# A change to a kernel

A Trainium2 kernel in Tile for eight cores. Each change is traced through the code before it is run; then its result is given, and at the end why.

## The inputs

From the reference program:

~~~python
kernel_name = 'mk_seq_preln_d1_jaxref_r4_345135'
~~~

The reference program's inputs, by name, type and shape, before any split over the cores:

~~~text
L0_attn_x: bfloat16 [1, 2048, 512]
L0_attn_ln1_g: bfloat16 [512]
L0_attn_ln1_b: bfloat16 [512]
L0_attn_ln2_g: bfloat16 [512]
L0_attn_ln2_b: bfloat16 [512]
L0_attn_tm_g: bfloat16 [512]
L0_attn_tm_b: bfloat16 [512]
L0_attn_time_decay: bfloat16 [512]
L0_attn_time_first: bfloat16 [512]
L0_attn_Wk: bfloat16 [512, 512]
L0_attn_Wv: bfloat16 [512, 512]
L0_attn_Wr: bfloat16 [512, 512]
L0_attn_Wo: bfloat16 [512, 512]
L0_attn_bo: bfloat16 [512]
L0_attn_cm_g: bfloat16 [512]
L0_attn_cm_b: bfloat16 [512]
L0_attn_Wck: bfloat16 [512, 2048]
L0_attn_Wcv: bfloat16 [2048, 512]
L0_attn_Wcr: bfloat16 [512, 512]
L0_ffn_gate_w: bfloat16 [512, 32]
L0_ffn_e_bias: bfloat16 [32]
L0_ffn_Wu: bfloat16 [32, 512, 256]
L0_ffn_Wd: bfloat16 [32, 256, 512]
L0_ffn_Wsu: bfloat16 [512, 1024]
L0_ffn_Wsd: bfloat16 [1024, 512]
~~~

## The kernel

This version passes the check below.

~~~python
import concourse.bass as bass
import concourse.tile as tile
from concourse import mybir
from concourse.replica_groups import get_cc_xor_peer_info
BF = mybir.dt.bfloat16
F32 = mybir.dt.float32
I32 = mybir.dt.int32
U32 = mybir.dt.uint32
AF = mybir.ActivationFunctionType
OP = mybir.AluOpType
AX = mybir.AxisListType
GROUPS = [list(range(8))]
def input_shard_spec():
    return {"L0_attn_x": (None, ("core_a", "core_b", "hbm"), None)}
def kernel(tc, ins, outs):
    nc = tc.nc
    ins = {k.replace("L0_attn_", "").replace("L0_ffn_", ""): v for k, v in ins.items()}
    out = outs[0]
    with tc.sbuf_pool(name="wts", bufs=1) as W, tc.sbuf_pool(name="act", bufs=1) as A, tc.sbuf_pool(
        name="exp", bufs=9
    ) as E, tc.sbuf_pool(name="tmp", bufs=2) as M, tc.psum_pool(name="ps", bufs=1) as PS, tc.tile_pool(name="hop", bufs=1, space=bass.MemoryType.DRAM) as D:
        ET = mybir.EngineType
        with tc.manual_schedule(engines={ET.PE, ET.DVE, ET.Activation, ET.Pool}):
            def gate(ins_list, after):
                for d in ins_list:
                    tc.add_manual_dep(
                        d.ins,
                        after.ins.name,
                        mybir.DependencyInfo(mybir.DependencyClass.Sync, mybir.DependencyReason.DATA),
                        reason="keep the DMA queues short around an exchange",
                    )
            x = A.tile([128, 2, 512], BF, name="x")
            xsrc = ins["x"][0].rearrange("(p t) n -> p t n", t=2)
            vb = W.tile([128, 6, 4], BF, name="vb")
            vec = W.tile([128, 4, 4], F32, name="vec")
            vecc = W.tile([128, 2, 4], F32, name="vecc")
            vec_names = ["time_decay", "tm_g", "tm_b", "time_first", "cm_g", "cm_b"]
            def bvec(name, eng, n=512):
                v = W.tile([128, n], BF, name="b_" + name)
                return v, eng.dma_start(out=v[:], in_=ins[name][None, :].broadcast_to([128, n]))
            def wload(name, kk, n, pat="(p k) n -> p k n", pieces=1):
                w = W.tile([128, kk, n], BF, name="w_" + name)
                src = ins[name].rearrange(pat, k=kk)
                ds = []
                for i in range(pieces):
                    s = slice(i * kk // pieces, (i + 1) * kk // pieces)
                    ds.append(nc.sync.dma_start(out=w[:, s, :], in_=src[:, s, :]))
                return w, ds
            nc.sync.dma_start(out=x[:, 0, :], in_=xsrc[:, 0, :])
            for i in range(6):
                nc.scalar.dma_start(out=vb[:, i, :], in_=ins[vec_names[i]].rearrange("(p k) -> p k", k=4))
            nc.sync.dma_start(out=x[:, 1, :], in_=xsrc[:, 1, :])
            g1, _ = bvec("ln1_g", nc.sync)
            b1, _ = bvec("ln1_b", nc.sync)
            wv, _ = wload("Wv", 4, 512)
            wr, _ = wload("Wr", 4, 512)
            wo, _ = wload("Wo", 4, 512)
            mhalf = W.tile([128, 1], F32, name="mhalf")
            nc.vector.memset(mhalf[:], -0.5)
            tab = W.tile([128, 1], F32, name="tab")
            nc.scalar.activation(out=tab[:], in_=mhalf[:], func=AF.Exp)
            bo = W.tile([128, 512], BF, name="bo")
            nc.vector.memset(bo[:], 0.0)
            nc.sync.dma_start(out=bo[0:1, :], in_=ins["bo"][None, :])
            g2, _ = bvec("ln2_g", nc.sync)
            b2, _ = bvec("ln2_b", nc.sync)
            wcr, _ = wload("Wcr", 4, 512)
            wck, d_ck = wload("Wck", 4, 2048, pieces=2)
            wcv, d_cv = wload("Wcv", 16, 512, pat="(k p) n -> p k n", pieces=2)
            gw, d_gw = wload("gate_w", 4, 32)
            ebias, d_eb = bvec("e_bias", nc.sync, 32)
            wsu, d_su = wload("Wsu", 4, 1024)
            wsd, d_sd = wload("Wsd", 8, 512, pat="(k p) n -> p k n")
            gate2 = d_ck[1:] + d_cv + d_gw + [d_eb] + d_su + d_sd
            warm = W.tile([128, 512], BF, name="warm")
            nc.vector.memset(warm[:], 0.0)
            ones = W.tile([128, 128], BF, name="ones")
            nc.vector.memset(ones[:], 1.0)
            hal1 = A.tile([128, 9, 4], F32, name="hal1")
            hal2 = A.tile([128, 9, 4], F32, name="hal2")
            nc.vector.memset(hal1[:], 0.0)
            nc.vector.memset(hal2[:], 0.0)
            vev = A.tile([128, 8, 8], F32, name="vev")
            pid = nc.vector.partition_id()
            tl_i = W.tile([128, 256], I32, name="tl_i")
            nc.gpsimd.iota(tl_i[:], pattern=[[-1, 2], [-2, 128]], base=255, channel_multiplier=0)
            cf_i = W.tile([128, 8], I32, name="cf_i")
            nc.gpsimd.iota(cf_i[:], pattern=[[-256, 8]], base=7 * 256, channel_multiplier=0)
            ident = W.tile([128, 128], F32, name="ident")
            nc.gpsimd.memset(ident[:], 0.0)
            nc.gpsimd.affine_select(
                out=ident[:], in_=ident[:], compare_op=OP.not_equal, fill=1.0, base=0, pattern=[[-1, 128]], channel_multiplier=1
            )
            iot_i = W.tile([128, 32], I32, name="iot_i")
            nc.gpsimd.iota(iot_i[:], pattern=[[1, 32]], base=0, channel_multiplier=0)
            iot = W.tile([128, 32], F32, name="iot")
            nc.gpsimd.tensor_copy(out=iot[:], in_=iot_i[:])
            identb = W.tile([128, 128], BF, name="identb")
            nc.gpsimd.tensor_copy(out=identb[:], in_=ident[:])
            def late_consts():
                nc.gpsimd.tensor_copy(out=vecc[:], in_=vb[:, 4:6, :])
                tri = W.tile([128, 128], BF, name="tri")
                nc.gpsimd.memset(tri[:], 1.0)
                nc.gpsimd.affine_select(
                    out=tri[:], in_=tri[:], compare_op=OP.is_ge, fill=0.0, base=0, pattern=[[1, 128]], channel_multiplier=-1
                )
                io_i = W.tile([128, 256], I32, name="tl_i")
                nc.gpsimd.iota(io_i[:], pattern=[[1, 256]], base=1, channel_multiplier=0)
                slots = W.tile([128, 256], BF, name="slots")
                nc.gpsimd.tensor_copy(out=slots[:], in_=io_i[:])
                return tri, slots
            wps = PS.tile([128, 512], F32, name="acc0")
            def keep_warm(n, dst=None):
                for i in range(n):
                    nc.tensor.matmul(wps[:] if dst is None else dst[i % len(dst)], warm[:, 0:128], warm[:], start=True, stop=True)
            init_y = [PS.tile([128, 512], F32, name=f"yT{i}") for i in range(2)]
            init_c = PS.tile([128, 512], F32, name="cbb")
            def stats(src, eps, nm):
                st = M.tile([128, 6], F32, name="st" + nm)
                mv = M.tile([128, 2], F32, name="mv" + nm)
                nc.vector.bn_stats(out=st[:], in_=src)
                nc.vector.bn_aggr(out=mv[:], in_=st[:])
                n = len(eps)
                ve = M.tile([128, n], F32, name="ve" + nm)
                rs = M.tile([128, n], F32, name="rs" + nm)
                for i, (sc, ep) in enumerate(eps):
                    nc.vector.tensor_scalar(
                        out=ve[:, i : i + 1], in0=mv[:, 1:2], scalar1=sc, scalar2=ep, op0=OP.mult, op1=OP.add
                    )
                nc.gpsimd.tensor_tensor(out=rs[:], in0=ve[:], in1=mhalf[:].broadcast_to([128, n]), op=OP.pow)
                return mv, rs
            def normalize(dst, src, mv, rs):
                nc.vector.tensor_scalar(out=dst, in0=src, scalar1=mv[:, 0:1], scalar2=rs, op0=OP.subtract, op1=OP.mult)
            def transpose(src, wide):
                ps = [
                    PS.tile([128, 2, 128], F32, name=f"yT{i}") if wide else PS.tile([128, 2, 128], F32, name="mm", bufs=3)
                    for i in range(2)
                ]
                tp = [ps[k // 2][:, k % 2, :] for k in range(4)]
                for k in range(4):
                    nc.tensor.transpose(tp[k], src[:, k::4], ident[:])
                return ps, tp
            def affine_cols(dst, src, g, b):
                for k in range(4):
                    if k < 2:
                        nc.scalar.activation(
                            out=dst[:, k, :], in_=src[k], func=AF.Identity, scale=g[:, k : k + 1], bias=b[:, k : k + 1]
                        )
                    else:
                        nc.vector.tensor_scalar(
                            out=dst[:, k, :], in0=src[k], scalar1=g[:, k : k + 1], scalar2=b[:, k : k + 1], op0=OP.mult, op1=OP.add
                        )
            def broadcast(dst, src):
                with tc.collective(replica_groups=GROUPS, shared_outs=[dst], sems=1) as cc:
                    (recv,) = cc.sems
                    inc = cc.remote_dma_broadcast_einops(dst, src, remote_sem=recv, repeat="R p f -> S p R f")
                    cc.wait_inc(recv, inc, acquire=[dst])
            def alternate(*gens):
                gens = list(gens)
                while gens:
                    for g in list(gens):
                        try:
                            next(g)
                        except StopIteration:
                            gens.remove(g)
            a = [A.tile([128, 512], F32, name=f"a{t}") for t in range(2)]
            xlnT = [A.tile([128, 4, 132], F32, name=f"xlnT{t}") for t in range(2)]
            xhi = [A.tile([128, 4, 128], BF, name=f"xhi{t}") for t in range(2)]
            xlo = [A.tile([128, 4, 128], BF, name=f"xlo{t}") for t in range(2)]
            last1 = A.tile([128, 4], F32, name="last1")
            td, tmg, tmb, tf = [vec[:, i, :] for i in range(4)]
            cmg, cmb = vecc[:, 0, :], vecc[:, 1, :]
            decT = W.tile([128, 4, 256], F32, name="decT")
            fac = W.tile([128, 8, 4], F32, name="fac")
            omtf = W.tile([128, 4], F32, name="omtf")
            st0 = [None, None]
            def ln1(t):
                mv, rs = st0[t] = stats(x[:, t, :], [(1.0 + 1e-12, 1e-17), (1.0, 1e-5)], "0")
                yield
                t0 = M.tile([128, 512], F32, name="af")
                nc.vector.scalar_tensor_tensor(
                    out=t0[:], in0=x[:, t, :], scalar=mv[:, 0:1], in1=g1[:], op0=OP.subtract, op1=OP.mult
                )
                if t == 1:
                    nc.gpsimd.tensor_copy(out=vec[:, 0, :], in_=vb[:, 0, :])
                    nc.gpsimd.tensor_copy(out=vec[:, 1:4, :], in_=vb[:, 1:4, :])
                    nc.gpsimd.tensor_scalar(out=omtf[:], in0=tf, scalar1=-1.0, scalar2=1.0, op0=OP.mult, op1=OP.add)
                    for h in range(4):
                        nc.scalar.activation(out=decT[:, h, :], in_=tl_i[:], func=AF.Exp, scale=td[:, h : h + 1])
                    for h in range(4):
                        nc.scalar.activation(out=fac[:, :, h], in_=cf_i[:], func=AF.Exp, scale=td[:, h : h + 1])
                yield
                x1 = M.tile([128, 512], F32, name="big")
                nc.vector.scalar_tensor_tensor(out=x1[:], in0=t0[:], scalar=rs[:, 0:1], in1=b1[:], op0=OP.mult, op1=OP.add)
                mv1, rs1 = stats(x1[:], [(1.0, 1e-12)], "1")
                yield
                xn = M.tile([128, 512], F32, name="xn")
                normalize(xn[:], x1[:], mv1, rs1[:])
                _, tp = transpose(xn, t == 1)
                keep_warm(2)
                yield
                affine_cols(xlnT[t][:, :, 1:129], tp, tmg, tmb)
                if t == 1:
                    nc.vector.tensor_copy(out=last1[:], in_=xlnT[1][:, :, 128])
                nc.vector.tensor_copy(out=xhi[t][:], in_=xlnT[t][:, :, 1:129])
                nc.vector.tensor_sub(out=xlo[t][:], in0=xlnT[t][:, :, 1:129], in1=xhi[t][:])
            keep_warm(2, [y_[:] for y_ in init_y])
            keep_warm(1, [init_c[:]])
            keep_warm(25)
            alternate(ln1(0), ln1(1))
            broadcast(hal1[:, 1:9, :], last1[:])
            def mm_tok(ps, hi, lo, w, off=0):
                n = 0
                for src in (hi, lo):
                    for k in range(4):
                        nc.tensor.matmul(ps[:], src[:, k, off : off + 128], w[:, k, :], start=n == 0, stop=n == 7)
                        n += 1
            mhi = [A.tile([128, 4, 128], BF, name=f"mhi{t}") for t in range(2)]
            mlo = [A.tile([128, 4, 128], BF, name=f"mlo{t}") for t in range(2)]
            r = [A.tile([128, 512], F32, name=f"r{t}") for t in range(2)]
            vpart = A.tile([128, 2, 4], F32, name="vpart")
            def mix_self(t):
                mt = A.tile([128, 4, 128], F32, name=f"hgT{t}")
                m = [mt[:, k, :] for k in range(4)]
                for k in range(4):
                    nc.scalar.activation(out=m[k], in_=xlnT[t][:, k, 1:129], func=AF.Copy, scale=tf[:, k : k + 1])
                return m
            def mix(t, m):
                mixT = M.tile([128, 4, 128], F32, name="mixT")
                prev = xlnT[0][:, :, 1:129] if t == 1 else xlnT[1][:, :, 0:128]
                for k in range(4):
                    nc.vector.scalar_tensor_tensor(
                        out=mixT[:, k, :], in0=prev[:, k, :], scalar=omtf[:, k : k + 1], in1=m[k], op0=OP.mult, op1=OP.add
                    )
                nc.scalar.activation(out=mhi[t][:], in_=mixT[:], func=AF.Copy)
                return mixT
            def mixlo(t, mixT):
                nc.vector.tensor_sub(out=mlo[t][:], in0=mixT[:], in1=mhi[t][:])
            def vmm(t):
                ps = PS.tile([128, 4, 128], F32, name="mm", bufs=3)
                for h in range(4):
                    n = 0
                    for src in (xhi[t], xlo[t]):
                        for k in range(4):
                            nc.tensor.matmul(ps[:, h, :], wv[:, k, h::4], src[:, k, :], start=n == 0, stop=n == 7)
                            n += 1
                return ps
            def vred(t, ps):
                for h in range(4):
                    junk = M.tile([128, 128], F32, name="junk")
                    nc.vector.scalar_tensor_tensor(
                        out=junk[:],
                        in0=ps[:, h, :],
                        scalar=1.0,
                        in1=decT[:, h, t * 128 : (t + 1) * 128],
                        op0=OP.mult,
                        op1=OP.mult,
                        accum_out=vpart[:, t, h : h + 1],
                    )
            def rmm(t):
                ps = PS.tile([128, 512], F32, name="mm", bufs=3)
                mm_tok(ps, mhi[t], mlo[t], wr)
                return ps
            def rsig(t, ps):
                nc.scalar.activation(out=r[t][:], in_=ps[:], func=AF.Sigmoid)
            vps0 = vmm(0)
            vps1 = vmm(1)
            mself1 = mix_self(1)
            mself0 = mix_self(0)
            vred(0, vps0)
            m1 = mix(1, mself1)
            vred(1, vps1)
            broadcast(vev[:], vpart[:].rearrange("p t h -> p (t h)"))
            tri, slots = late_consts()
            mixlo(1, m1)
            keep_warm(2)
            r1ps = rmm(1)
            nc.vector.tensor_copy(out=xlnT[1][:, :, 0], in_=hal1[:, bass.ds(pid, 1), :].rearrange("p o k -> p (o k)"))
            m0 = mix(0, mself0)
            mixlo(0, m0)
            rsig(1, r1ps)
            keep_warm(2)
            vo = PS.tile([128, 512], F32, name="yT0")
            nc.tensor.matmul(vo[:], ones[:], bo[:], start=True, stop=False)
            r0ps = rmm(0)
            rsig(0, r0ps)
            for t in range(2):
                nc.gpsimd.tensor_scalar(
                    out=a[t][:], in0=x[:, t, :], scalar1=st0[t][0][:, 0:1], scalar2=st0[t][1][:, 1:2], op0=OP.subtract, op1=OP.mult
                )
            vsc = A.tile([128, 8, 2, 4], F32, name="vsc")
            vev4 = vev[:].rearrange("p c (t h) -> p c t h", t=2)
            g_vev = nc.vector.tensor_mul(out=vsc[:], in0=vev4, in1=fac[:, :, None, :].broadcast_to([128, 8, 2, 4]))
            gate(gate2, g_vev)
            vmix = A.tile([128, 4], F32, name="vmix")
            nc.vector.tensor_reduce(out=vmix[:], in_=vsc[:].rearrange("p c t h -> p h (c t)"), op=OP.add, axis=AX.X)
            vB = A.tile([128, 2, 4], BF, name="vB")
            nc.vector.tensor_copy(out=vB[:, 0], in_=vmix[:])
            nc.vector.tensor_sub(out=vB[:, 1], in0=vmix[:], in1=vB[:, 0])
            for j in range(2):
                for h in range(4):
                    nc.tensor.matmul(
                        vo[:], vB[:, j, h : h + 1].broadcast_to([128, 128]), wo[:, h, :], start=False, stop=j == 1 and h == 3
                    )
            xx2 = x2 = [A.tile([128, 512], F32, name=f"x2{t}") for t in range(2)]
            chi = [A.tile([128, 4, 132], BF, name=f"chi{t}") for t in range(2)]
            clo = [A.tile([128, 4, 132], BF, name=f"clo{t}") for t in range(2)]
            rc = [A.tile([128, 512], F32, name=f"r{t}") for t in range(2)]
            khi = [A.tile([128, 16, 128], BF, name=f"khi{t}") for t in range(2)]
            klo = [A.tile([128, 16, 128], BF, name=f"klo{t}") for t in range(2)]
            last2 = A.tile([128, 4], F32, name="last2")
            def rcmm(t):
                ps = PS.tile([128, 512], F32, name="mm", bufs=3)
                mm_tok(ps, chi[t], clo[t], wcr, off=2)
                nc.scalar.activation(out=rc[t][:], in_=ps[:], func=AF.Sigmoid)
            def ln2(t):
                nc.vector.tensor_mul(out=r[t][:], in0=r[t][:], in1=vo[:])
                if t == 1:
                    yield
                nc.vector.tensor_add(out=x2[t][:], in0=r[t][:], in1=a[t][:])
                yield
                mv2, rs2 = stats(x2[t][:], [(1.0, 1e-12)], "2")
                yield
                t0 = M.tile([128, 512], F32, name="af")
                nc.vector.scalar_tensor_tensor(
                    out=t0[:], in0=x2[t][:], scalar=mv2[:, 0:1], in1=g2[:], op0=OP.subtract, op1=OP.mult
                )
                c1 = M.tile([128, 512], F32, name="big")
                nc.vector.scalar_tensor_tensor(out=c1[:], in0=t0[:], scalar=rs2[:], in1=b2[:], op0=OP.mult, op1=OP.add)
                mv3, rs3 = stats(c1[:], [(1.0, 1e-12)], "3")
                yield
                cn = M.tile([128, 512], F32, name="xn")
                normalize(cn[:], c1[:], mv3, rs3[:])
                if t == 1:
                    yield
                _, tp = transpose(cn, t == 1)
                if t == 0:
                    keep_warm(2)
                yield
                xcT = M.tile([128, 4, 128], F32, name="mixT")
                affine_cols(xcT, tp, cmg, cmb)
                if t == 1:
                    nc.vector.tensor_copy(out=last2[:], in_=xcT[:, :, 127])
                nc.vector.tensor_copy(out=chi[t][:, :, 2:130], in_=xcT[:])
                nc.vector.tensor_sub(out=clo[t][:, :, 2:130], in0=xcT[:], in1=chi[t][:, :, 2:130])
                yield
            def kcmm(src, off):
                for ig in range(4):
                    ps = PS.tile([128, 512], F32, name="mm", bufs=3)
                    for j in range(4):
                        ii = ig * 4 + j
                        n = 0
                        for s in (chi[src], clo[src]):
                            for k in range(4):
                                nc.tensor.matmul(
                                    ps[:, j * 128 : (j + 1) * 128],
                                    wck[:, k, ii * 128 : (ii + 1) * 128],
                                    s[:, k, off : off + 128],
                                    start=n == 0,
                                    stop=n == 7,
                                )
                                n += 1
                    rl = M.tile([128, 512], F32, name="af")
                    nc.scalar.activation(out=rl[:], in_=ps[:], func=AF.Relu)
                    sq = M.tile([128, 512], F32, name="big")
                    nc.vector.tensor_mul(out=sq[:], in0=rl[:], in1=rl[:])
                    sl = slice(ig * 4, ig * 4 + 4)
                    sq4 = sq[:].rearrange("p (i t) -> p i t", i=4)
                    nc.scalar.activation(out=khi[src][:, sl, :], in_=sq4, func=AF.Copy)
                    nc.vector.tensor_sub(out=klo[src][:, sl, :], in0=sq4, in1=khi[src][:, sl, :])
                    yield
            def vcmm(src, nm, part, ps=None, n=8):
                if ps is None:
                    ps = PS.tile([128, 512], F32, name=nm)
                for ii in range(part * n, part * n + n):
                    for s, kk in enumerate((khi[src], klo[src])):
                        nc.tensor.matmul(ps[:], kk[:, ii, :], wcv[:, ii, :], start=ii == 0 and s == 0, stop=ii == 15 and s == 1)
                return ps
            keep_warm(28)
            l0, l1 = ln2(0), ln2(1)
            for step in (l0, l0, l0, l1, l0, l1, l1, l0):
                next(step)
            rcmm(0)
            next(l1)
            next(l1)
            k0 = kcmm(0, 2)
            next(k0)
            next(k0)
            next(l1)
            next(l1)
            for t in range(2):
                nc.gpsimd.tensor_add(out=xx2[t][:], in0=x2[t][:], in1=x[:, t, :])
            broadcast(hal2[:, 1:9, :], last2[:])
            hsel = A.tile([128, 4], F32, name="hsel")
            g_hal2 = nc.gpsimd.tensor_copy(out=hal2[:, 0, :], in_=hal2[:, 0, :])
            next(k0)
            next(k0)
            rcmm(1)
            vc1 = vcmm(0, "acc1", 0)
            nc.vector.tensor_copy(out=hsel[:], in_=hal2[:, bass.ds(pid, 1), :].rearrange("p o k -> p (o k)"))
            nc.vector.tensor_copy(out=chi[1][:, :, 1], in_=hsel[:])
            nc.vector.tensor_sub(out=clo[1][:, :, 1], in0=hsel[:], in1=chi[1][:, :, 1])
            vcmm(0, "acc1", 1, vc1)
            X1 = [A.tile([128, 512], F32, name=f"a{t}") for t in range(2)]
            hhi = A.tile([128, 4, 2, 128], BF, name="hhi")
            hlo = A.tile([128, 4, 2, 128], BF, name="hlo")
            hb_y = W.tile([128, 4, 512], BF, name="decT")
            hb = hb_y[:, 0:2, :]
            ysb = hb_y[:, 2:4, :].rearrange("p a (b c) -> p (a b) c", b=2)
            S = A.tile([128, 2, 4, 256], BF, name="khi0")
            ST = A.tile([128, 4, 4, 128], BF, name="klo0")
            hgT = [A.tile([128, 4, 256], BF, name=f"hgT{i}") for i in range(2)]
            scb = A.tile([128, 4, 128], BF, name="xlo0")
            nc.gpsimd.memset(scb[:], 0.0)
            cbg = A.tile([128, 4, 512], BF, name="khi1")[:, :, 0:256]
            memb = A.tile([128, 2, 4], BF, name="memb")
            cnt_i = A.tile([128, 4], I32, name="cnt_i")
            def topk_eq(src, kk, n, nm):
                mx = M.tile([128, 8], F32, name="mx8" + nm)
                ix = M.tile([128, 8], U32, name="ix8" + nm)
                eq = M.tile([128, kk, n], F32, name="eq" + nm)
                nc.vector.max(out=mx[:], in_=src)
                nc.vector.max_index(out=ix[:], in_max=mx[:], in_values=src)
                nc.vector.tensor_tensor(
                    out=eq[:],
                    in0=iot_i[:, None, :n].broadcast_to([128, kk, n]),
                    in1=ix[:, :kk, None].broadcast_to([128, kk, n]),
                    op=OP.is_equal,
                )
                return eq
            banks = []
            turns = [0]
            def bank():
                turns[0] += 1
                return banks[turns[0] % 4]
            def fresh():
                return PS.tile([128, 512], F32, name="mm", bufs=3)
            def moe_in(t, vc):
                nc.vector.tensor_mul(out=rc[t][:], in0=rc[t][:], in1=vc[:])
                nc.vector.tensor_add(out=X1[t][:], in0=rc[t][:], in1=xx2[t][:])
                mv4, rs4 = stats(X1[t][:], [(1.0, 1e-5)], "4")
                hn = M.tile([128, 512], F32, name="xn")
                normalize(hn[:], X1[t][:], mv4, rs4[:])
                yield
                if t == 1:
                    tpa = PS.tile([128, 4, 128], F32, name="yT0")[:]
                else:
                    tpa = bank()[:].rearrange("p (a b) -> p a b", a=4)
                for k in range(4):
                    nc.tensor.transpose(tpa[:, k, :], hn[:, k::4], ident[:])
                yield
                nc.scalar.activation(out=hhi[:, :, t, :], in_=tpa, func=AF.Copy)
                nc.vector.tensor_sub(out=hlo[:, :, t, :], in0=tpa, in1=hhi[:, :, t, :])
                nc.scalar.activation(out=hb[:, t, :], in_=hn[:], func=AF.Copy)
                yield
                lg = bank() if t == 0 else PS.tile([128, 512], F32, name="cbb")
                n = 0
                for src in (hhi, hlo):
                    for k in range(4):
                        nc.tensor.matmul(lg[:, 0:32], src[:, k, t, :], gw[:, k, :], start=n == 0, stop=n == 7)
                        n += 1
                sc = M.tile([128, 32], F32, name="sc")
                nc.scalar.activation(out=sc[:], in_=lg[:, 0:32], func=AF.Sigmoid)
                sfc = M.tile([128, 32], F32, name="sfc")
                nc.vector.tensor_add(out=sfc[:], in0=sc[:], in1=ebias[:])
                m8 = M.tile([128, 4, 8], F32, name="m8")
                gs = M.tile([128, 8], F32, name="gs")
                nc.vector.memset(gs[:], -3.0e38)
                for g in range(4):
                    nc.vector.max(out=m8[:, g, :], in_=sfc[:, g * 8 : (g + 1) * 8])
                nc.vector.tensor_add(out=gs[:, 0:4], in0=m8[:, :, 0], in1=m8[:, :, 1])
                eqg = topk_eq(gs[:], 2, 4, "g")
                gm = M.tile([128, 4], F32, name="gm")
                nc.vector.tensor_add(out=gm[:], in0=eqg[:, 0, :], in1=eqg[:, 1, :])
                ms = M.tile([128, 32], F32, name="ms")
                nc.vector.tensor_mul(
                    out=ms[:].rearrange("p (g e) -> p g e", g=4),
                    in0=sfc[:].rearrange("p (g e) -> p g e", g=4),
                    in1=gm[:, :, None].broadcast_to([128, 4, 8]),
                )
                eqe = topk_eq(ms[:], 4, 32, "e")
                sel = M.tile([128, 32], F32, name="sel")
                nc.vector.tensor_reduce(out=sel[:], in_=eqe[:].rearrange("p j e -> p e j"), op=OP.add, axis=AX.X)
                nc.vector.tensor_reduce(
                    out=memb[:, t, :], in_=sel[:].rearrange("p (g e) -> p g e", g=4), op=OP.max, axis=AX.X
                )
                yield
                rk = bank() if t == 0 else PS.tile([128, 512], F32, name="cbb")
                nc.tensor.matmul(rk[:, 0:4], tri[:], memb[:, t, :], start=True, stop=t == 1)
                if t == 0:
                    nc.tensor.matmul(rk[:, 0:4], ones[:], memb[:, 1, :], start=False, stop=True)
                    for u in (1, 0):
                        nc.tensor.matmul(rk[:, 4:8], ones[:], memb[:, u, :], start=u == 1, stop=u == 0)
                wsel = M.tile([128, 32], F32, name="wsel")
                wsum = M.tile([128, 1], F32, name="wsum")
                nc.vector.scalar_tensor_tensor(
                    out=wsel[:], in0=sel[:], scalar=1.0, in1=sc[:], op0=OP.mult, op1=OP.mult, accum_out=wsum[:]
                )
                pos = M.tile([128, 4], F32, name="pos")
                nc.vector.tensor_mul(out=pos[:], in0=rk[:, 0:4], in1=memb[:, t, :])
                if t == 0:
                    nc.vector.tensor_scalar(out=cnt_i[:], in0=rk[:, 4:8], scalar1=1.0, scalar2=None, op0=OP.max)
                nc.vector.tensor_scalar(out=wsum[:], in0=wsum[:], scalar1=1e-20, scalar2=None, op0=OP.add)
                for g in range(4):
                    if g == 1:
                        winv = M.tile([128, 1], F32, name="winv")
                        nc.vector.reciprocal(out=winv[:], in_=wsum[:])
                    if g == 2:
                        nc.vector.tensor_scalar(
                            out=scb[:, t, 0:32], in0=wsel[:], scalar1=winv[:], scalar2=2.5, op0=OP.mult, op1=OP.mult
                        )
                    nc.vector.tensor_scalar(
                        out=S[:, t, g, :], in0=slots[:], scalar1=pos[:, g : g + 1], scalar2=None, op0=OP.is_equal
                    )
            sact = [A.tile([128, 8, 128], BF, name=f"sact{t}") for t in range(2)]
            def shared_up(t, new_bank):
                for ig in range(2):
                    ps = new_bank()
                    for j in range(4):
                        ii = ig * 4 + j
                        for k in range(4):
                            nc.tensor.matmul(
                                ps[:, j * 128 : (j + 1) * 128],
                                wsu[:, k, ii * 128 : (ii + 1) * 128],
                                hhi[:, k, t, :],
                                start=k == 0,
                                stop=k == 3,
                            )
                    rl = M.tile([128, 512], BF, name="rle")
                    nc.scalar.activation(out=rl[:], in_=ps[:], func=AF.Relu)
                    nc.vector.tensor_mul(
                        out=sact[t][:, ig * 4 : ig * 4 + 4, :].rearrange("p i t -> p (i t)"), in0=rl[:], in1=rl[:]
                    )
            acc = [None, None]
            def shared_down(t):
                acc[t] = PS.tile([128, 512], F32, name=f"acc{t}")
                for ii in range(8):
                    nc.tensor.matmul(acc[t][:], sact[t][:, ii, :], wsd[:, ii, :], start=ii == 0, stop=False)
            m1 = moe_in(1, vc1)
            k1 = kcmm(1, 1)
            next(m1)
            next(k1)
            next(k1)
            next(m1)
            next(k1)
            next(k1)
            vc0 = vcmm(1, "acc0", 0, n=4)
            next(m1)
            next(m1)
            vcmm(1, "acc0", 1, vc0, n=4)
            vcmm(1, "acc0", 2, vc0, n=4)
            next(m1, None)
            shared_up(1, fresh)
            vcmm(1, "acc0", 3, vc0, n=4)
            banks += [PS.tile([128, 512], F32, name="mm", bufs=3) for _ in range(3)] + [PS.tile([128, 512], F32, name="cbb")]
            yT = [PS.tile([128, 2, 256], F32, name=f"yT{i}") for i in range(2)]
            m0 = moe_in(0, vc0)
            next(m0)
            shared_down(1)
            keep_warm(6, [b_[:] for b_ in banks] + [y_[:].rearrange("p a b -> p (a b)") for y_ in yT])
            next(m0)
            keep_warm(2, [yT[0][:].rearrange("p a b -> p (a b)")])
            next(m0)
            next(m0)
            shared_up(0, bank)
            keep_warm(6, [yT[0][:].rearrange("p a b -> p (a b)")])
            next(m0, None)
            def eload(e):
                wu = E.tile([128, 4, 256], BF, name="wu")
                wd = E.tile([128, 2, 512], BF, name="wd")
                d1 = nc.sync.dma_start(out=wu[:], in_=ins["Wu"][e].rearrange("(p k) i -> p k i", k=4))
                d2 = nc.sync.dma_start(out=wd[:], in_=ins["Wd"][e].rearrange("(k p) n -> p k n", p=128))
                if e < 9:
                    gate([d1, d2], g_hal2)
                return wu, wd
            def gather(g):
                for half in range(2):
                    ps = bank()[:].rearrange("p (a b) -> p a b", a=2)
                    for kk in range(2):
                        for t in (1, 0):
                            o_, i_ = ps[:, kk, :], S[:, t, g, :]
                            if g:
                                o_, i_ = shaped(o_, g), shaped(i_, g)
                            nc.tensor.matmul(o_, hb[:, t, half * 2 + kk :: 4], i_, start=t == 1, stop=t == 0)
                    dst = hgT[g % 2][:, half * 2 : half * 2 + 2, :]
                    if half == 0:
                        nc.scalar.activation(out=dst, in_=ps, func=AF.Copy)
                    else:
                        nc.vector.tensor_copy(out=dst, in_=ps)
            def gather_cb(g):
                ps = bank()[:, 0:256]
                for t in (1, 0):
                    o_, i_ = (shaped(ps, g), shaped(S[:, t, g, :], g)) if g else (ps, S[:, t, g, :])
                    nc.tensor.matmul(o_, scb[:, t, :], i_, start=t == 1, stop=t == 0)
                nc.scalar.activation(out=cbg[:, g, :], in_=ps, func=AF.Copy)
            cbB = W.tile([128, 4, 8, 256], BF, name="w_Wcv")
            def spread_dma(g):
                hop = D.tile([8, 256], BF, name=f"hop{g}")
                nc.gpsimd.dma_start(out=hop[:], in_=cbg[8 * g : 8 * g + 8, g, :])
                nc.gpsimd.dma_start(out=cbB[:, g, :, :], in_=hop[:][None, :, :].broadcast_to([128, 8, 256]))
            def turn(g):
                ps = bank()[:].rearrange("p (a b) -> p a b", a=4)
                for st in range(2):
                    for t in range(2):
                        nc.tensor.matmul(
                            ps[:, st * 2 + t, :], S[:, t, g, st * 128 : (st + 1) * 128], identb[:], start=True, stop=True
                        )
                nc.scalar.activation(out=ST[:, g, :, :], in_=ps, func=AF.Copy)
            def shaped(ap, g):
                return ap.shape_from_register(nc.tensor.shape_register(g))
            def spread(g, e):
                ps = bank()[:].rearrange("p (a b) -> p a b", a=2)
                for i in range(2):
                    nc.tensor.matmul(
                        shaped(ps[:, i, :], g),
                        identb[:, e + i : e + i + 1].broadcast_to([128, 128]),
                        shaped(cbg[:, g, :], g),
                        start=True,
                        stop=True,
                    )
                w = M.tile([128, 2, 256], BF, name="cbp", bufs=3)
                nc.scalar.activation(out=w[:], in_=ps, func=AF.Copy)
                return w
            def eup(g, e, wu, w):
                ps = bank()[:].rearrange("p (a b) -> p a b", a=2)
                for j in range(2):
                    for k in range(4):
                        nc.tensor.matmul(
                            shaped(ps[:, j, :], g),
                            wu[:, k, j * 128 : (j + 1) * 128],
                            shaped(hgT[g % 2][:, k, :], g),
                            start=k == 0,
                            stop=k == 3,
                        )
                rl = M.tile([128, 2, 256], BF, name="rle")
                nc.scalar.activation(out=rl[:], in_=ps, func=AF.Relu)
                ae = M.tile([128, 2, 256], BF, name="ae", bufs=4)
                t1 = M.tile([128, 2, 256], BF, name="t1e")
                nc.vector.tensor_mul(out=t1[:], in0=rl[:], in1=w[:, None, :].broadcast_to([128, 2, 256]))
                nc.vector.tensor_mul(out=ae[:], in0=t1[:], in1=rl[:])
                return ae
            def edown(g, e, wd, ae):
                for ob in range(4):
                    for j in range(2):
                        nc.tensor.matmul(
                            shaped(yT[ob // 2][:, ob % 2, :], g),
                            wd[:, j, ob * 128 : (ob + 1) * 128],
                            shaped(ae[:, j, :], g),
                            start=e % 8 == 0 and j == 0 and ob % 2 == 0,
                            stop=e % 8 == 7 and j == 1 and ob % 2 == 1,
                        )
            yb = [None, None]
            def leave(g):
                nc.scalar.activation(out=ysb[:, 0:2, :], in_=yT[0][:], func=AF.Copy)
                nc.vector.tensor_copy(out=ysb[:, 2:4, :], in_=yT[1][:])
            def turn_y(g):
                for st in range(2):
                    ps = bank()
                    for ob in range(4):
                        nc.tensor.matmul(
                            ps[:, ob * 128 : (ob + 1) * 128],
                            ysb[:, ob, st * 128 : (st + 1) * 128],
                            identb[:],
                            start=True,
                            stop=True,
                        )
                    yb[st] = M.tile([128, 512], BF, name="yb")
                    if st == 0:
                        nc.vector.tensor_copy(out=yb[st][:], in_=ps[:])
                    else:
                        nc.scalar.activation(out=yb[st][:], in_=ps, func=AF.Copy)
            def combine(g):
                for t in (1, 0):
                    for st in range(2):
                        nc.tensor.matmul(
                            acc[t][:], ST[:, g, st * 2 + t, :], yb[st][:], start=False, stop=g == 3 and st == 1
                        )
            gather(0)
            gather_cb(0)
            shared_down(0)
            for g in range(4):
                n_g = nc.tensor.value_load(cnt_i[0:1, g : g + 1], min_val=1, max_val=256)
                nc.tensor.move_shape([nc.tensor.shape_register(g)], [[(1, n_g)]])
            pend = []
            later = {}
            wts = {0: spread(0, 0)}
            for i in range(32 + 4):
                g, e = i // 8, i
                if pend and (len(pend) > 2 or i >= 32):
                    q = pend.pop(0)
                    edown(*q)
                    if q[1] % 8 == 7:
                        leave(q[0])
                        later[i + 1] = [lambda g_=q[0]: turn_y(g_)]
                        later[i + 2] = [lambda g_=q[0]: combine(g_)]
                if i < 32:
                    wu, wd = eload(e)
                    w = wts[e // 2][:, e % 2, :] if g == 0 else cbB[:, g, e % 8, :]
                    pend.append((g, e, wd, eup(g, e, wu, w)))
                    if e % 2 == 0 and e < 6:
                        wts[e // 2 + 1] = spread(0, e + 2)
                    if e < 6 and e % 2 == 1:
                        gather_cb(e // 2 + 1)
                        spread_dma(e // 2 + 1)
                if e % 8 == 3 and g < 4:
                    turn(g)
                if e % 8 == 5 and g < 3:
                    gather(g + 1)
                for f in later.pop(i, []):
                    f()
            for i in sorted(later):
                for f in later[i]:
                    f()
            om = A.tile([128, 2, 512], BF, name="x")
            osrc = out[0].rearrange("(r p t) n -> p r t n", r=8, t=2)
            oall = W.tile([128, 2, 8, 512], BF, name="w_Wck")
            nc.gpsimd.memset(oall[:], 0.0)
            for t in (1, 0):
                nc.vector.tensor_add(out=om[:, t, :], in0=acc[t][:], in1=X1[t][:])
            with tc.collective(replica_groups=GROUPS, shared_outs=[oall[:]], sems=2) as cc:
                for arm in tc.SwitchCoreId([ET.Pool]):
                    rank = arm.logical % 8
                    base = arm.logical - rank
                    to_first = [get_cc_xor_peer_info(base + r, r, node_id_4=arm.node_id_4) for r in range(1, 8)]
                    if not rank:
                        cc.wait_entry_barrier(synchronizes=[])
                    for t in (1, 0):
                        if rank:
                            peer = to_first[rank - 1]
                            cc.remote_dma(
                                oall[:, t, rank, :],
                                om[:, t, :],
                                remote_sem=cc.sems[t],
                                pid=peer.peer_pid,
                                routing_id=peer.peer_routing_id,
                                dma_engine_mask=peer.peer_dma_mask,
                            )
                        else:
                            cc.wait_inc(
                                cc.sems[t], sum(p.peer_dma_mask.bit_count() for p in to_first), acquire=[oall[:, t]]
                            )
            for t in (1, 0):
                nc.scalar.dma_start(out=osrc[:, 0, t, :], in_=om[:, t, :])
                nc.sync.dma_start(out=osrc[:, 1:8, t, :], in_=oall[:, t, 1:8, :])
~~~

## The check

Each version is built for the chip and then run in the instruction-level simulator with its race detector on. The run must end, and the outputs must be finite and agree with the reference within bounds. A version can fail by a data race, a semaphore race, a deadlock, NaN or inf, wrong values, a read of memory that it has not written, or a refusal by the build. The simulator fills memory that was never written with NaN and refuses most reads of bytes that still belong to an earlier tile. Tile gives a tile its slot at its first write; tiles of one tag take their slots in the order in which the code first writes them, while other ready work may be reordered; a deadlock over slots is found when the kernel is built. The race detector takes semaphore waits and drains, with what follows from them, as order. Queue order serves between TensorE's matmuls and transposes, except in the row-tile case below; on another engine it does not order a compute instruction's write after an earlier compute instruction's read, whatever the distance. It also counts as data races, when nothing orders them, two engines on one PSUM bank and 32-partition quadrant, reads included; two matmuls from different row tiles of one tiling mode into one bank and quadrant; and two Pool instructions in which different Q7 cores both read or both write the same 16 partitions, the cores being counted from each operand's start partition. A wait on an engine's compute instruction covers its earlier compute instructions. Most reads of SBUF or PSUM bytes last written under another tensor's name are refused, padding included.

## Change 1, to the kernel above

~~~diff
--- before.py
+++ after.py
@@ -608,6 +608,8 @@
                 nc.scalar.activation(out=ST[:, g, :, :], in_=ps, func=AF.Copy)
             def shaped(ap, g):
                 return ap.shape_from_register(nc.tensor.shape_register(g))
+            def pair(ap, g):
+                return ap.shape_from_register(nc.scalar.shape_register(g))
             def spread(g, e):
                 ps = bank()[:].rearrange("p (a b) -> p a b", a=2)
                 for i in range(2):
@@ -633,7 +635,7 @@
                             stop=k == 3,
                         )
                 rl = M.tile([128, 2, 256], BF, name="rle")
-                nc.scalar.activation(out=rl[:], in_=ps, func=AF.Relu)
+                nc.scalar.activation(out=pair(rl[:], g), in_=pair(ps, g), func=AF.Relu)
                 ae = M.tile([128, 2, 256], BF, name="ae", bufs=4)
                 t1 = M.tile([128, 2, 256], BF, name="t1e")
                 nc.vector.tensor_mul(out=t1[:], in0=rl[:], in1=w[:, None, :].broadcast_to([128, 2, 256]))
@@ -681,6 +683,9 @@
             for g in range(4):
                 n_g = nc.tensor.value_load(cnt_i[0:1, g : g + 1], min_val=1, max_val=256)
                 nc.tensor.move_shape([nc.tensor.shape_register(g)], [[(1, n_g)]])
+            for g in range(4):
+                n_g = nc.scalar.value_load(cnt_i[0:1, g : g + 1], min_val=1, max_val=256)
+                nc.scalar.move_shape([nc.scalar.shape_register(g)], [[(1, n_g), (256, 2)]])
             pend = []
             later = {}
             wts = {0: spread(0, 0)}
~~~

### Trace

1. The diff, hunk by hunk.
 - Hunk 1 adds `pair(ap, g)`, which gives an access pattern a shape taken from ScalarE shape register g.
 - Hunk 2 alters the Relu in `eup`: both `rl[:]` (SBUF, tag `rle`, pool `M`, bufs 2, [128, 2, 256] BF) and `ps` (one of the four banks, viewed [128, 2, 256] F32) go through `pair`.
 - Hunk 3 adds four ScalarE loads of `cnt_i[0:1, g : g + 1]` and four `move_shape` calls with `[(1, n_g), (256, 2)]`. No tag, semaphore or space is added.

2. Hunk 3: who writes `cnt_i`? `nc.vector.tensor_scalar(out=cnt_i[:], in0=rk[:, 4:8], scalar1=1.0, ...)` in `moe_in` at t == 0, all four columns, under that name. The last `next(m0, None)` traces it before these loads. The existing TensorE loads read the same four words. ScalarE's loads are one more reader across engines, which Tile's dependency tracking orders behind the VectorE write. It closes: no race there.

3. Is the shape right? With `(1, n_g), (256, 2)` the run is n_g elements at step 1, repeated twice at step 256. For `ps`, `p (a b)` with a=2 gives b=256 elements a row, so the second run starts at element 256, where j = 1 writes. For `rl`, [128, 2, 256] has the same step. With n_g at most 256 (`max_val=256`) the last element is 256 + 255 = 511, inside both operands. Nothing runs out of bounds. Whether the builder takes a register shape on a ScalarE activation is not printed, and the Trainium skill does not say; start addresses and dtypes are unchanged, and the PSUM side is a read.

4. Which columns of `ps` does the Relu now read? The matmuls in `eup` write `shaped(ps[:, j, :], g)`, so n_g columns of each half. Relu reads exactly those, and this side reads less than before. Before the change it also read columns n_g..255, which the bank tiles had from `keep_warm(6, [b_[:] for b_ in banks] + ...)`. The PSUM side closes.

5. Which columns of `rl` are written, and which are read? `rl = M.tile([128, 2, 256], BF, name="rle")` is a new tile on every call of `eup`. Its one writer is the Relu, which now writes columns 0..n_g-1 of each half. The next reader is `nc.vector.tensor_mul(out=t1[:], in0=rl[:], in1=w[...])`, with no `pair`: all 256 columns of both halves. The second product, `in0=t1[:], in1=rl[:]`, reads all of `rl` again.

6. Could n_g be 256 every time, so that nothing is left over? A core routes 256 tokens (two tiles of 128). `eqg = topk_eq(gs[:], 2, 4, "g")` keeps two of four groups a token, and `memb` marks groups that hold one of the four chosen experts. With scores that stay positive after masking, at most two groups a token are marked, so the four counts add to about 512 at most and cannot all be 256. An average near 128 leaves columns 128..255 and 384..511 unwritten.

7. First trip, i = 0, g = 0, n_0 say 130: `rl` takes one of the two `rle` slots. Earlier tiles of that tag are the [128, 512] BF tiles of `shared_up`, each written whole: four calls over two slots. Bytes 260..511 and 772..1023 of each partition therefore still hold a `shared_up` tile's data. Trip i = 1 takes the other slot, in the same state. A middle trip, i = 12 (g = 1), finds remnants of earlier `eup` tiles, and so does i = 31. No memset or full-width write of these tiles exists.

8. Does it matter that the leftover values are finite and unused? `edown` takes `shaped(ae[:, j, :], g)`, so stale columns never reach `yT`; values would agree. But the check refuses the read itself: bytes still belonging to an earlier tile. Reuse of the tag does not make the new tile the owner of those bytes. The other full-width readers stay sound: `leave` reads `yT`, filled by `keep_warm`, and `ae` and `t1` are written whole.

9. Weighing: the register setup, ordering and addresses close. The fault is the full-width `tensor_mul` over a partly written `rl`, met at the first expert with n_0 below 256, on every schedule. A builder refusal of the ScalarE register shape is the lesser possibility, as is a simulator that counts slots of one name as one tensor. The forecast is a refused read of another tile's data.

Verdict before the run: it reads memory that it has not written, or goes out of bounds (chance of passing: 10 in 100).

### Result

The version read memory that it had not written, or went out of bounds.

~~~text
concourse.bass_interp.WorkerFailure: Worker process crashed during simulation: 1 (exit code 1), 2 (exit code 1), 3 (exit code 1), 4 (exit code 1), 5 (exit code 1), 6 (exit code 1), 7 (exit code 1), 8 (exit code 1)
Worker 1 raised RuntimeError: Attempt to read data for sbuf tensor rle_1444 (id: 218) accessed memory that's potentially conflicting with
- rle_1247 (line 529, id: 208)
(The other workers' errors are in this exception's `raised`, and on stderr.)
~~~

## Trying a fix

Steps 5 and 7 found it: worker 1's `rle_1444` (id: 218) is a tile of `eup`, and `rle_1247` (line 529, id: 208) is the `shared_up` tile formerly in its slot. The columns the Relu leaves need a write under the new name; a memset supplies it.

~~~diff
--- before.py
+++ after.py
@@ -636,4 +636,5 @@
                         )
                 rl = M.tile([128, 2, 256], BF, name="rle")
+                nc.vector.memset(rl[:], 0.0)
                 nc.scalar.activation(out=pair(rl[:], g), in_=pair(ps, g), func=AF.Relu)
                 ae = M.tile([128, 2, 256], BF, name="ae", bufs=4)
~~~

The memset writes all 512 elements before the narrowed Relu, so both full-width products read bytes of their own tile, and the tail of `ae` becomes zero. It adds no tile and no space. The slot now waits for VectorE's older reads, and ScalarE waits for the memset; both point backwards in the code. The remaining risk is how Tile and the simulator handle a register-shaped ScalarE write, which the first fault may have hidden. Chance of passing: 84 in 100.

The patched version passed the check.

The run confirms that a full write of `rl` ends the refusal; no chip ran it. It does not show that any used value changed: `edown` takes n_g columns, so the memset only quiets the check. The patch keeps the narrowed Relu but adds 32 VectorE memsets, each ahead of its Relu. Narrowing both products instead would be another place, which no run tested.

## Why change 1 failed

The rule is the check's: most reads of SBUF or PSUM bytes last written under another tensor's name are refused, even where the result is discarded. Before the change, `nc.scalar.activation(out=rl[:], in_=ps, func=AF.Relu)` wrote every column that the two products read.

Only the checker objects. The products are elementwise, and `edown` reads `shaped(ae[:, j, :], g)`, so no stale column reaches `yT`. The chip was not run.

The trace in hindsight. The forecast was right, and steps 5 and 7 decided it.

The "four calls over two slots" of step 7 are calls of `M.tile`: `shared_up` is called twice, for t = 1 and t = 0, and each call makes two `rle` tiles.

Step 7 is too general about later trips. At i = 12 only columns from n_1 up to n_0 - 1 of each half can hold an earlier `eup` tile's data, and only if n_0 is above n_1. The columns that no earlier trip reached still hold a `shared_up` tile's data, and the same can be so at i = 31.

Step 6 rests on an assumption that masked scores stay positive; the biases are not printed. The refusal shows that some column was left unwritten. The doubt in steps 3 and 9 about a register shape on a ScalarE activation is settled: the build went through, and the patched version keeps `pair` and passes. The refusal also closes the doubt about slots of one name.

To carry over. When a write is narrowed to a run-time shape, check that every later read of that tile stays within bytes written under the tile's own name, by this write or by another.
